# A change to a kernel

A Trainium2 kernel in raw Bass. Each change is traced through the code before it is run; then its result is given, and at the end why.

## The inputs

From the reference program:

~~~python
kernel_name = 'mk_perceiver_d1_seqx_r8_647c93'
~~~

The reference program's inputs, by name, type and shape:

~~~text
x: float32 [16, 32, 128]
ctx_1024: float32 [16, 512, 128]
L0_attn_wq: float32 [128, 128]
L0_attn_bq: float32 [128]
L0_attn_wkv: float32 [128, 64]
L0_attn_bkv: float32 [64]
L0_attn_wo: float32 [128, 128]
L0_attn_bo: float32 [128]
L0_attn_qn_w: float32 [8]
L0_attn_kn_w: float32 [8]
L0_ffn_gate_w: float32 [8, 128]
L0_ffn_rms_w: float32 [128]
L0_ffn_W1: float32 [8, 352, 128]
L0_ffn_W2: float32 [8, 352, 128]
L0_ffn_W3: float32 [8, 128, 352]
~~~

## The kernel

This version passes the check below. Parts that the changes do not touch are left out, as marked.

~~~python
from contextlib import ExitStack
import concourse.bass as bass
from concourse import mybir
F32 = mybir.dt.float32
F32R = mybir.dt.float32r
U32 = mybir.dt.uint32
ALU = mybir.AluOpType
ACT = mybir.ActivationFunctionType
AX_X = mybir.AxisListType.X
P = 128
LN_EPS, QK_EPS, RMS_EPS = 1e-5, 1e-8, 1e-6
GELU_CUBIC = 0.044715
GELU_SCALE = 0.7978845608028654
STAGE_SLOT = {
    "norm_x": 0, "latents_t": 1, "cross_scores": 2, "gelu_t": 3, "cross_out": 4,
    "norm_1": 5, "qkv": 6, "head_norm": 8, "scores": 8, "probs": 9, "values": 10, "project": 11,
    "norm_2": 12, "tokens_t": 13, "route": 14, "weights_t": 15,
}
SLOT_STRIDE = 2
FFN_START = 16
FFN_PER_SLOT = 3
SPLIT_START = 12
SPLITS_PER_SLOT = 2
RING = 4
SPLIT = 2
def bass_perceiver_block(nc, x, ctx_rows, ctx_cols, wqkv, bqkv, head_w, wo, bo, gate_w, rms_w, w12_d, w3,
                         ident, score_bias, batch_head_mask, value_mask, expert_ids, out):
    N, D = x.shape
    NB, S = ctx_cols.shape[1], ctx_cols.shape[2]
    T = N // NB
    BT = P // T
    NT = N // P
    SC = S // P
    NKV = value_mask.shape[1]
    KV = wqkv.shape[1] - D >> 1
    HD = KV // NKV
    QK = D + KV
    E = gate_w.shape[1]
    CHUNKS = w12_d.shape[2] // P
    DE = w12_d.shape[2] // E
    HALF = 2 * P
    TPH = HALF // P
    HALVES = N // HALF
    YW = KV + NKV
    plan = [(STAGE_SLOT[s] + SLOT_STRIDE * q, q, n, s) for q in range(NT) for n, s in enumerate(STAGE_SLOT)]
    for i in range(HALVES * CHUNKS):
        first = FFN_START + i // FFN_PER_SLOT
        plan.append((max(first, STAGE_SLOT["weights_t"] + 1 + SLOT_STRIDE * (TPH * (i // CHUNKS + 1) - 1)), NT, i, "expert"))
    for i in range(CHUNKS // SPLIT):
        plan.append((SPLIT_START + i // SPLITS_PER_SLOT, NT + 1, i, "split"))
    plan = [(s, n if s in ("expert", "split") else q) for _, q, n, s in sorted(plan)]
    BANKS = [
        {"cross_scores": "act_done", "scores": "pre_done"},
        {"gelu_t": "actT_done", "probs": "probsT_done", "weights_t": "w_bcast_done"},
        {"latents_t": "xnT0_done", "norm_1": "xn1T_rep_done", "tokens_t": "yT_hi_done"},
        {"cross_out": "x1_done", "qkv": "v_biased", "values": "y_heads_done", "project": "x2_done",
         "route": "logits_copied"},
    ]
    FREED_BY = {}
    for bank in BANKS:
        users = [(stage, q) for stage, q in plan if stage in bank]
        for (before, q0), user in zip(users, users[1:]):
            FREED_BY[user] = bank[before], (2 if before == "weights_t" else 1) * (q0 + 1)
    with ExitStack() as stack:
        def sb(name, shape, dt=F32):
            return stack.enter_context(nc.sbuf_tensor(name, shape, dt))
        def pb(name):
            return stack.enter_context(nc.psum_tensor(name, [P, 512], F32))
        def sem(name):
            return stack.enter_context(nc.semaphore(name))
# ... lines 71 to 73 left out
        wqkv_sb = sb("wqkv_sb", [P, QK + KV])
        bqkv_sb = sb("bqkv_sb", [P, QK + KV])
        head_sb = sb("head_sb", [P, QK])
# ... lines 77 to 81 left out
        w_bcast = ctx_c[:, 0:E, :]
        w3_sb = ctx_r[:, 0:2 * BT, :, :].rearrange("p b c d -> p (b c) d")[:, 0:CHUNKS, :]
        ident_sb = sb("ident_sb", [P, P])
        bias_sb = sb("bias_sb", [P, NKV, T])
        bh_mask = sb("bh_mask", [P, BT * NKV])
        v_mask = sb("v_mask", [P, NKV])
# ... lines 88 to 94 left out
        minus_half = sb("minus_half", [P, D // HD + NKV])
        xn = sb("xn", [P, 3, NT, D])
        xnT = sb("xnT", [P, 3, NT, P])
        xn1T_rep = sb("xn1T_rep", [P, 2, BT, NKV, T])
        gelu_rows = sb("gelu_rows", [P, 2, S])
        actT = sb("actT", [P, 2, SC, P])
        x1 = sb("x1", [P, NT, D])
        qk = sb("qk", [P, NT, QK])
        qk_sq = sb("qk_sq", [P, 2, QK])
        qk_ms = sb("qk_ms", [P, NT, QK // HD])
        qk_rs = sb("qk_rs", [P, NT, QK // HD])
        v_biased = sb("v_biased", [P, 2, BT, KV])
        v_all = sb("v_all", [P, NT, BT, YW])
        qkT = sb("qkT", [P, NT, QK])
        k_blocks = sb("k_blocks", [P, 2, BT * NKV, T])
        pre = sb("pre", [P, 2, BT * NKV, T])
        row_max = sb("row_max", [P, NT, BT * NKV])
        probs = sb("probs", [P, 2, BT * NKV, T])
# ... lines 113 to 129 left out
        w_first = sb("w_first", [P, NT, E])
        w_second = sb("w_second", [P, NT, E])
        w_full = sb("w_full", [P, NT, E])
        logit_sb = sb("logit_sb", [P, NT, E])
        ffn_t = sb("ffn_t", [P, 2, HALF])
        ffn_u = sb("ffn_u", [P, 2, HALF])
        ffn_v = sb("ffn_v", [P, 3, HALF])
        ffn_h = sb("ffn_h", [P, 3, HALF])
        combT = sb("combT", [P, HALVES, HALF])
        row_ps = pb("row_ps")
        wide_ps = pb("wide_ps")
        small_ps = pb("small_ps")
        outs_ps = pb("outs_ps")
        expert_ps = [pb(f"expert_ps{i}") for i in range(3)]
        comb_ps = pb("comb_ps")
        names = """x_in consts_in attn_in ffn_small_in w3_in
            minus_half_set
            stats0_done stats1_done stats2_done mean0_done mean1_done mean2_done var0_done var1_done var2_done
            rstd0_done rstd1_done rstd2_done xn0_done xn1_done xn2_done xnT0_ps xnT1_ps xnT0_done xnT1_done xn1T_rep_done
            h_done sq_done cubic_done th_done act_done actT_ps actT_done cross_done x1_done
            x1b_done head_w_done sums_set qkv_done qk_done qk_sq_done qk_sum_done qk_ms_done qk_rs_done
            v_biased v_done qk_scaled qk_ready qkT_done k_blocks_done s_done pre_done max_done centred_done
            probs_done probsT_ps probsT_done y_done inv_done y_heads_done yT_heads_done o_done x2_done
            rms_steps rms_done y_tok_done resid_done yT_ps yT_done yT_hi_done yT_lo_done
            logits_done logits_copied top_done top_id_done top_idf_done diff_done exp_done denom_done
            p1_done p2_done w_first_done w_second_done w_full_done w_ps w_bcast_done
            w_hi_done w_lo_done gates_ps tanh_done u_done expert_read h_piece_done h_whole_done down_done
            combT_done out_ps out_ready stored""".split()
        s = {n: sem(n) for n in names}
        w12_in = [sem(f"w12_in{n}") for n in range(RING)]
        ctx_in = [sem(f"ctx_in{q}") for q in range(NT)]
        block = stack.enter_context(nc.Block())
        def batches(q):
            return slice(BT * q, BT * q + BT)
        def tile(q):
            return slice(P * q, P * q + P)
        def half(h):
            return slice(HALF * h, HALF * h + HALF)
        def experts_of(c):
            at, found = 0, []
            while at < P:
                e = (c * P + at) // DE
                n = min((e + 1) * DE - c * P, P) - at
                n = min(n, {0: P, 64: 64}.get(at, 32))
                found.append((e, at, n))
                at += n
            return found
        PIECES = []
# ... lines 178 to 181 left out
        def h_ready(eng, i):
            whole, pieces = PIECES[i]
            if len(experts_of(i % CHUNKS)) == 1:
                eng.wait_ge(s["h_whole_done"], whole)
            else:
                eng.wait_ge(s["h_piece_done"], pieces)
        @block.sync
        def _(sp):
            sp.dma_start(x_sb[:], x.rearrange("(q p) d -> p q d", p=P)).then_inc(s["x_in"], 16)
            sp.dma_start(ident_sb[:], ident).then_inc(s["consts_in"], 16)
            for q in range(NT):
                sp.dma_start(ctx_c[:, batches(q), :], ctx_cols[:, batches(q), :]).then_inc(ctx_in[q], 16)
                sp.dma_start(ctx_r[:, batches(q), :, :], ctx_rows[:, batches(q), :, :]).then_inc(ctx_in[q], 16)
                if q == 0:
                    sp.dma_start(wqkv_sb[:], wqkv).then_inc(s["attn_in"], 16)
                    sp.dma_start(bqkv_sb[:], bqkv.partition_broadcast(P)).then_inc(s["attn_in"], 16)
                    sp.dma_start(head_sb[:], head_w.partition_broadcast(P)).then_inc(s["attn_in"], 16)
                    sp.dma_start(wo_sb[:], wo).then_inc(s["attn_in"], 16)
                    sp.dma_start(bo_sb[:], bo.partition_broadcast(P)).then_inc(s["attn_in"], 16)
                    sp.dma_start(bias_sb[:], score_bias).then_inc(s["attn_in"], 16)
                    sp.dma_start(bh_mask[:], batch_head_mask).then_inc(s["attn_in"], 16)
                    sp.dma_start(v_mask[:], value_mask).then_inc(s["attn_in"], 16)
                    sp.dma_start(gate_sb[:], gate_w).then_inc(s["ffn_small_in"], 16)
                    sp.dma_start(rms_sb[:], rms_w.partition_broadcast(P)).then_inc(s["ffn_small_in"], 16)
                    sp.dma_start(ids_sb[:], expert_ids.partition_broadcast(P)).then_inc(s["ffn_small_in"], 16)
            for n in range(CHUNKS // SPLIT):
                if n >= RING:
                    sp.wait_ge(s["w_lo_done"], n - RING + 1)
                sp.dma_start(w12[:, n % RING, :, :], w12_d[:, :, n * SPLIT * P:(n + 1) * SPLIT * P]).then_inc(w12_in[n % RING], 16)
                if n == RING - 1:
                    sp.wait_ge(s["cross_done"], 2)
                    sp.dma_start(w3_sb, w3).then_inc(s["w3_in"], 16)
            out_v = out.rearrange("(q p) d -> q p d", p=P)
            for q in range(NT):
                sp.wait_ge(s["out_ready"], q + 1)
                sp.dma_start(out_v[q], resid[:, q, :]).then_inc(s["stored"], 16)
            sp.wait_ge(s["stored"], 16 * NT)
        ATTN_IN, FFN_SMALL_IN = 16 * 8, 16 * 3
        @block.tensor
        def _(pe):
            pe.wait_ge(s["consts_in"], 16)
            def bank_free(stage, q):
                if (stage, q) in FREED_BY:
                    signal, count = FREED_BY[stage, q]
                    pe.wait_ge(s[signal], count)
            def transpose_rows(q, src, src_ready, done, stage):
                pe.wait_ge(src_ready, q + 1)
                bank_free(stage, q)
                pe.transpose(small_ps[:, 0:P], src, ident_sb[:]).then_inc(done, 1)
            def down(i):
                h, c = divmod(i, CHUNKS)
                h_ready(pe, i)
                if i == 0:
                    pe.wait_ge(s["w3_in"], 16)
                if c == 0 and h:
                    pe.wait_ge(s["combT_done"], h)
                pe.matmul(comb_ps[:, 0:HALF], w3_sb[:, c, :], ffn_h[:, i % 3, :],
                          start=(c == 0), stop=(c == CHUNKS - 1)).then_inc(s["down_done"], 1)
            for stage, q in plan:
                if stage == "latents_t":
                    transpose_rows(q, xn[:, 0, q, :], s["xn0_done"], s["xnT0_ps"], stage)
                elif stage == "cross_scores":
# ... lines 244 to 267 left out
                elif stage == "qkv":
                    pe.wait_ge(s["xnT1_done"], q + 1)
                    pe.wait_ge(s["attn_in"], ATTN_IN)
                    bank_free(stage, q)
                    pe.matmul(outs_ps[:, 0:QK], xnT[:, 1, q, :], wqkv_sb[:, 0:QK], start=True, stop=True)
                    pe.wait_ge(s["xn1T_rep_done"], q + 1)
                    for j in range(BT):
                        rows = xn1T_rep[:, q % 2, j, :, :].rearrange("p g t -> p (g t)")
                        mm = pe.matmul(outs_ps[:, QK + KV * j:QK + KV * j + KV], rows, wqkv_sb[:, QK:QK + KV],
                                       start=True, stop=True)
                    mm.then_inc(s["qkv_done"], 1)
                elif stage == "scores":
                    pe.wait_ge(s["k_blocks_done"], q + 1)
                    bank_free(stage, q)
                    pe.matmul(row_ps[:, :], qkT[:, q, 0:D], k_blocks[:, q % 2, :, :].rearrange("p a t -> p (a t)"),
# ... lines 283 to 304 left out
                elif stage == "route":
                    pe.wait_ge(s["yT_done"], q + 1)
                    pe.wait_ge(s["ffn_small_in"], FFN_SMALL_IN)
                    bank_free(stage, q)
                    pe.matmul(outs_ps[:, 0:E], yT[:, tile(q)], gate_sb[:], start=True, stop=True).then_inc(s["logits_done"], 1)
                elif stage == "weights_t":
                    pe.wait_ge(s["w_full_done"], q + 1)
                    for part in range(2):
                        if part == 0:
                            bank_free(stage, q)
                        else:
                            pe.wait_ge(s["w_bcast_done"], 2 * q + 1)
                        for k in range(E // 2):
                            e = part * (E // 2) + k
                            mm = pe.matmul(wide_ps[:, P * k:P * k + P], w_full[:, q, e:e + 1].broadcast_to([P, P]),
                                           ident_sb[:], start=True, stop=True)
                        mm.then_inc(s["w_ps"], 1)
                elif stage == "expert":
                    i = q
                    h, c = divmod(i, CHUNKS)
# ... lines 325 to 342 left out
            for q in range(NT):
# ... lines 344 to 349 left out
                pe.transpose(bank[:, 0:P], combT[:, q // TPH, P * (q % TPH):P * (q % TPH) + P],
                             ident_sb[:]).then_inc(s["out_ps"], 1)
        @block.scalar
        def _(act):
            for stage, q in plan:
                if stage == "latents_t":
                    act.wait_ge(s["xnT0_ps"], q + 1)
                    act.activation(xnT[:, 0, q, :], small_ps[:, 0:P], ACT.Copy).then_inc(s["xnT0_done"], 1)
                elif stage == "cross_scores":
                    act.wait_ge(s["h_done"], q + 1)
                    if q >= 2:
                        act.wait_ge(s["actT_ps"], q - 1)
                    act.activation(gelu_rows[:, q % 2, :], row_ps[:, :], ACT.Square).then_inc(s["sq_done"], 1)
                    act.wait_ge(s["cubic_done"], q + 1)
                    act.activation(gelu_rows[:, q % 2, :], gelu_rows[:, q % 2, :], ACT.Tanh,
                                   scale=GELU_SCALE * GELU_CUBIC).then_inc(s["th_done"], 1)
                elif stage == "gelu_t":
                    act.wait_ge(s["actT_ps"], q + 1)
# ... lines 368 to 371 left out
                elif stage == "norm_1":
                    act.wait_ge(s["xnT1_ps"], q + 1)
                    act.activation(xnT[:, 1, q, :], small_ps[:, 0:P], ACT.Copy).then_inc(s["xnT1_done"], 1)
                    if q >= 2:
                        act.wait_ge(s["qkv_done"], q - 1)
                    act.activation(xn1T_rep[:, q % 2, :, :, :],
                                   small_ps[:, 0:P].rearrange("p (b t) -> p b t", t=T).unsqueeze(2).broadcast_to([P, BT, NKV, T]),
                                   ACT.Copy).then_inc(s["xn1T_rep_done"], 1)
                elif stage == "scores":
                    act.wait_ge(s["centred_done"], q + 1)
                    if q >= 2:
                        act.wait_ge(s["probsT_ps"], q - 1)
# ... lines 384 to 393 left out
                    act.activation(yT_hi[:, tile(q)], small_ps[:, 0:P], ACT.Copy).then_inc(s["yT_hi_done"], 1)
                elif stage == "route":
                    act.wait_ge(s["diff_done"], q + 1)
                    act.activation(ratio[:, q:q + 1], diff[:, q:q + 1], ACT.Exp).then_inc(s["exp_done"], 1)
                elif stage == "weights_t":
                    for part in range(2):
                        e = part * (E // 2)
                        act.wait_ge(s["w_ps"], 2 * q + part + 1)
                        act.wait_ge(s["h_done"], 2)
                        act.activation(w_bcast[:, e:e + E // 2, tile(q)],
                                       wide_ps[:, :].rearrange("p (e t) -> p e t", t=P), ACT.Copy,
                                       scale=0.5).then_inc(s["w_bcast_done"], 1)
                elif stage == "split":
                    cols = slice(q * SPLIT * P, (q + 1) * SPLIT * P)
                    act.wait_ge(w12_in[q % RING], 16 * (q // RING + 1))
                    act.activation(w12_hi[:, :, cols], w12[:, q % RING, :, :], ACT.Copy).then_inc(s["w_hi_done"], 1)
                elif stage == "expert":
# ... lines 411 to 416 left out
                    h, c = divmod(i, CHUNKS)
                    if h and c == 1:
                        act.wait_ge(s["down_done"], CHUNKS * h)
                        act.activation(combT[:, h - 1, :], comb_ps[:, 0:HALF], ACT.Copy).then_inc(s["combT_done"], 1)
            act.wait_ge(s["down_done"], CHUNKS * HALVES)
            act.activation(combT[:, HALVES - 1, :], comb_ps[:, 0:HALF], ACT.Copy).then_inc(s["combT_done"], 1)
        @block.gpsimd
        def _(pool):
            pool.memset(minus_half[:], -0.5).then_inc(s["minus_half_set"], 1)
            pool.wait_ge(s["minus_half_set"], 1)
            def rsqrt_var(k, q):
                pool.wait_ge(s[f"var{k}_done"], q + 1)
                pool.tensor_tensor(rstd[:, k, q:q + 1], var_eps[:, k, q:q + 1], minus_half[:, 0:1],
                                   ALU.pow).then_inc(s[f"rstd{k}_done"], 1)
            for stage, q in plan:
                if stage == "norm_x":
                    rsqrt_var(0, q)
                elif stage == "cross_out":
                    rsqrt_var(1, q)
                    pool.wait_ge(s["x1_done"], q + 1)
                    pool.wait_ge(s["attn_in"], ATTN_IN)
                    pool.tensor_tensor(x1b[:, q, :], x1[:, q, :], bo_sb[:], ALU.add).then_inc(s["x1b_done"], 1)
                elif stage == "qkv":
                    pool.wait_ge(s["qk_ms_done"], q + 1)
                    pool.tensor_tensor(qk_rs[:, q, :], qk_ms[:, q, :], minus_half[:, 0:QK // HD],
                                       ALU.pow).then_inc(s["qk_rs_done"], 1)
                elif stage == "project":
                    rsqrt_var(2, q)
                    r, v, m = rstd[:, 2, q:q + 1], mean_var[:, 2, q, 1:2], [rms[:, q, k:k + 1] for k in range(4)]
                    pool.wait_ge(s["rstd2_done"], q + 1)
                    pool.tensor_tensor(m[0], r, r, ALU.mult).then_inc(s["rms_steps"], 1)
                    pool.wait_ge(s["rms_steps"], 3 * q + 1)
                    pool.tensor_tensor(m[1], m[0], v, ALU.mult).then_inc(s["rms_steps"], 1)
                    pool.wait_ge(s["rms_steps"], 3 * q + 2)
                    pool.tensor_scalar(m[2], m[1], RMS_EPS, None, ALU.add).then_inc(s["rms_steps"], 1)
                    pool.wait_ge(s["rms_steps"], 3 * q + 3)
                    pool.tensor_tensor(m[3], m[2], minus_half[:, 0:1], ALU.pow).then_inc(s["rms_done"], 1)
                elif stage == "norm_2":
                    pool.wait_ge(s["xn2_done"], q + 1)
                    pool.tensor_tensor(resid[:, q, :], x2[:, q, :], xn[:, 2, q, :], ALU.add).then_inc(s["resid_done"], 1)
                elif stage == "tokens_t":
                    pool.wait_ge(s["yT_hi_done"], q + 1)
                    pool.tensor_tensor(yT_lo[:, tile(q)], yT[:, tile(q)], yT_hi[:, tile(q)].bitcast(F32),
                                       ALU.subtract).then_inc(s["yT_lo_done"], 1)
                elif stage == "expert":
                    i = q
                    h, c = divmod(i, CHUNKS)
                    if len(experts_of(c)) > 1:
                        continue
                    pool.wait_ge(s["expert_read"], i + 1)
                    if c == 0:
                        pool.wait_ge(s["w_bcast_done"], 2 * TPH * (h + 1))
                    if i >= 3:
                        pool.wait_ge(s["down_done"], i - 2)
                    (e, _, _), = experts_of(c)
                    pool.tensor_tensor(ffn_h[:, i % 3, :], ffn_v[:, i % 3, :], w_bcast[:, e, half(h)],
                                       ALU.mult).then_inc(s["h_whole_done"], 1)
        @block.vector
        def _(dve):
            def row_stats(k, q, src):
                dve.bn_stats(stats[:, k, q, :], src).then_inc(s[f"stats{k}_done"], 1)
                dve.wait_ge(s[f"stats{k}_done"], q + 1)
                dve.bn_aggr(mean_var[:, k, q, :], stats[:, k, q, :]).then_inc(s[f"mean{k}_done"], 1)
                dve.wait_ge(s[f"mean{k}_done"], q + 1)
                dve.tensor_scalar(var_eps[:, k, q:q + 1], mean_var[:, k, q, 1:2], LN_EPS, None,
                                  ALU.add).then_inc(s[f"var{k}_done"], 1)
            def normalise(k, q, src):
                dve.wait_ge(s[f"rstd{k}_done"], q + 1)
                dve.tensor_scalar(xn[:, k, q, :], src, mean_var[:, k, q, 0:1], rstd[:, k, q:q + 1],
                                  ALU.subtract, ALU.mult).then_inc(s[f"xn{k}_done"], 1)
            dve.wait_ge(s["x_in"], 16)
            for stage, q in plan:
                if stage == "norm_x":
                    row_stats(0, q, x_sb[:, q, :])
                elif stage == "latents_t":
# ... lines 492 to 509 left out
                elif stage == "qkv":
                    if q == 0:
# ... lines 512 to 514 left out
                        dve.tensor_copy(v_all[:, :, :, KV:YW].rearrange("p q b g -> p (q b) g"),
                                        v_mask[:].unsqueeze(1).broadcast_to([P, NT * BT, NKV])).then_inc(s["sums_set"], 1)
                    dve.wait_ge(s["qkv_done"], q + 1)
                    dve.tensor_tensor(qk[:, q, :], outs_ps[:, 0:QK], bqkv_sb[:, 0:QK], ALU.add).then_inc(s["qk_done"], 1)
                    if q >= 2:
                        dve.wait_ge(s["v_done"], q - 1)
                    dve.tensor_tensor(v_biased[:, q % 2, :, :],
                                      outs_ps[:, QK:QK + BT * KV].rearrange("p (b v) -> p b v", v=KV),
                                      bqkv_sb[:, QK:QK + KV].unsqueeze(1).broadcast_to([P, BT, KV]),
                                      ALU.add).then_inc(s["v_biased"], 1)
                    dve.wait_ge(s["qk_done"], q + 1)
                    dve.tensor_tensor(qk_sq[:, q % 2, :], qk[:, q, :], qk[:, q, :], ALU.mult).then_inc(s["qk_sq_done"], 1)
                    dve.wait_ge(s["qk_sq_done"], q + 1)
                    dve.tensor_reduce(qk_ms[:, q, :], qk_sq[:, q % 2, :].rearrange("p (h d) -> p h d", d=HD),
                                      AX_X, ALU.add).then_inc(s["qk_sum_done"], 1)
                    dve.wait_ge(s["qk_sum_done"], q + 1)
                    dve.tensor_scalar(qk_ms[:, q, :], qk_ms[:, q, :], 1.0 / HD, QK_EPS, ALU.mult,
                                      ALU.add).then_inc(s["qk_ms_done"], 1)
                    dve.wait_ge(s["v_biased"], q + 1)
                    dve.wait_ge(s["sums_set"], 1)
                    dve.tensor_tensor(v_all[:, q, :, 0:KV].rearrange("p b (g d) -> p b g d", g=NKV),
                                      v_biased[:, q % 2, :, :].rearrange("p b (g d) -> p b g d", g=NKV),
                                      v_mask[:].unsqueeze(1).unsqueeze(3).broadcast_to([P, BT, NKV, HD]),
                                      ALU.mult).then_inc(s["v_done"], 1)
                elif stage == "head_norm":
                    dve.wait_ge(s["qk_rs_done"], q + 1)
                    dve.wait_ge(s["head_w_done"], 1)
                    heads = qk[:, q, :].rearrange("p (h d) -> p h d", d=HD)
                    dve.tensor_tensor(heads, heads, qk_rs[:, q, :].unsqueeze(2).broadcast_to([P, QK // HD, HD]),
                                      ALU.mult).then_inc(s["qk_scaled"], 1)
                    dve.wait_ge(s["qk_scaled"], q + 1)
                    dve.tensor_tensor(qk[:, q, :], qk[:, q, :], head_sb[:], ALU.mult).then_inc(s["qk_ready"], 1)
                    dve.wait_ge(s["qk_ready"], q + 1)
                    dve.transpose(qkT[:, q, :], qk[:, q, :]).then_inc(s["qkT_done"], 1)
                    dve.wait_ge(s["qkT_done"], q + 1)
                    if q >= 2:
                        dve.wait_ge(s["s_done"], q - 1)
                    dve.tensor_tensor(k_blocks[:, q % 2, :, :],
                                      qkT[:, q, D:QK].unsqueeze(1).broadcast_to([P, BT * NKV, T]),
                                      bh_mask[:].unsqueeze(2).broadcast_to([P, BT * NKV, T]),
                                      ALU.mult).then_inc(s["k_blocks_done"], 1)
                elif stage == "scores":
# ... lines 557 to 564 left out
                    dve.tensor_reduce(row_max[:, q, :], pre[:, q % 2, :, :], AX_X, ALU.max).then_inc(s["max_done"], 1)
                    dve.wait_ge(s["max_done"], q + 1)
                    dve.tensor_tensor(pre[:, q % 2, :, :], pre[:, q % 2, :, :],
                                      row_max[:, q, :].unsqueeze(2).broadcast_to([P, BT * NKV, T]),
                                      ALU.subtract).then_inc(s["centred_done"], 1)
                elif stage == "values":
                    y = outs_ps[:, 0:BT * YW].rearrange("p (b n) -> p b n", n=YW)
                    dve.wait_ge(s["y_done"], q + 1)
                    dve.reciprocal(inv_sum[:, q, :, :], y[:, :, KV:YW]).then_inc(s["inv_done"], 1)
                    dve.wait_ge(s["inv_done"], q + 1)
                    dve.tensor_tensor(y_heads[:, q, :, :].rearrange("p b (g d) -> p b g d", g=NKV),
# ... lines 576 to 583 left out
                    dve.tensor_tensor(x2[:, q, :], outs_ps[:, 0:D], x1b[:, q, :], ALU.add).then_inc(s["x2_done"], 1)
# ... lines 585 to 593 left out
                elif stage == "route":
                    one = slice(q, q + 1)
                    dve.wait_ge(s["logits_done"], q + 1)
                    dve.tensor_copy(logit_sb[:, q, :], outs_ps[:, 0:E]).then_inc(s["logits_copied"], 1)
# ... lines 598 to 601 left out
                    dve.max_index(top_id[:, q, :], top[:, q, :], logit_sb[:, q, :]).then_inc(s["top_id_done"], 1)
                    dve.wait_ge(s["top_id_done"], q + 1)
                    dve.tensor_copy(top_idf[:, q, :], top_id[:, q, 0:2]).then_inc(s["top_idf_done"], 1)
                    dve.wait_ge(s["exp_done"], q + 1)
                    dve.tensor_scalar(denom[:, one], ratio[:, one], 1.0, None, ALU.add).then_inc(s["denom_done"], 1)
                    dve.wait_ge(s["denom_done"], q + 1)
                    dve.reciprocal(p_first[:, one], denom[:, one]).then_inc(s["p1_done"], 1)
                    dve.wait_ge(s["p1_done"], q + 1)
                    dve.tensor_tensor(p_second[:, one], ratio[:, one], p_first[:, one], ALU.mult).then_inc(s["p2_done"], 1)
# ... lines 611 to 614 left out
                    dve.tensor_scalar(w_second[:, q, :], ids_sb[:], top_idf[:, q, 1:2], p_second[:, one],
                                      ALU.is_equal, ALU.mult).then_inc(s["w_second_done"], 1)
                    dve.wait_ge(s["w_first_done"], q + 1)
                    dve.wait_ge(s["w_second_done"], q + 1)
                    dve.tensor_tensor(w_full[:, q, :], w_first[:, q, :], w_second[:, q, :], ALU.add).then_inc(s["w_full_done"], 1)
                elif stage == "split":
                    cols = slice(q * SPLIT * P, (q + 1) * SPLIT * P)
                    dve.wait_ge(s["w_hi_done"], q + 1)
                    dve.tensor_tensor(w12_lo[:, :, cols], w12[:, q % RING, :, :], w12_hi[:, :, cols].bitcast(F32),
                                       ALU.subtract).then_inc(s["w_lo_done"], 1)
                elif stage == "expert":
# ... lines 626 to 634 left out
                    h, c = divmod(i, CHUNKS)
                    if len(experts_of(c)) > 1:
                        dve.wait_ge(s["expert_read"], i + 1)
                        dve.wait_ge(s["w_bcast_done"], 2 * TPH * (h + 1))
                        if i >= 3:
                            dve.wait_ge(s["down_done"], i - 2)
                        for e, at, n in experts_of(c):
# ... lines 642 to 648 left out
def kernel(x, ctx_1024, L0_attn_wq, L0_attn_bq, L0_attn_wkv, L0_attn_bkv, L0_attn_wo, L0_attn_bo,
# ... lines 650 to 654 left out
    NB, T, D = x.shape
    S = ctx.shape[1]
    HD = L0_attn_qn_w.shape[0]
    H = D // HD
    KV = L0_attn_wkv.shape[1] // 2
    NKV = KV // HD
    REP = H // NKV
    E, DE = L0_ffn_W1.shape[:2]
    BT = P // T
    f32 = np.float32
    def grouped(a):
        a = np.asarray(a)
        return a.reshape(a.shape[:-1] + (NKV, REP, HD)).swapaxes(-3, -2).reshape(a.shape)
    part = np.arange(P)
# ... lines 669 to 674 left out
    arrays = {
# ... lines 676 to 680 left out
        "head_w": np.concatenate([np.tile(np.asarray(L0_attn_qn_w), H), np.tile(np.asarray(L0_attn_kn_w), NKV)]),
# ... lines 682 to 695 left out
    args = [nc.dram_tensor(n, a.shape, F32, kind="ExternalInput").ap() for n, a in arrays.items()]
    args.append(nc.dram_tensor("out_0", (NB * T, D), F32, kind="ExternalOutput").ap())
# ... lines 698 to 701 left out
~~~

## The check

Each version is built for the chip and then run in the instruction-level simulator with its race detector on. The run must end, and the outputs must be finite and agree with the reference within bounds. A version can fail by a data race, a semaphore race, a deadlock, NaN or inf, wrong values, a read of memory that it has not written, or a refusal by the build. The simulator fills memory that was never written with NaN and refuses most reads of bytes that still belong to an earlier tile. The race detector takes semaphore waits and drains, with what follows from them, as order. Queue order serves between TensorE's matmuls and transposes, except in the row-tile case below; on another engine it does not order a compute instruction's write after an earlier compute instruction's read, whatever the distance. It also counts as data races, when nothing orders them, two engines on one PSUM bank and 32-partition quadrant, reads included; two matmuls from different row tiles of one tiling mode into one bank and quadrant; and two Pool instructions in which different Q7 cores both read or both write the same 16 partitions, the cores being counted from each operand's start partition. A wait on an engine's compute instruction covers its earlier compute instructions. Most reads of SBUF or PSUM bytes last written under another tensor's name are refused, padding included.

## Change 1, to the kernel above

~~~diff
--- before.py
+++ after.py
@@ -12,11 +12,18 @@
 GELU_CUBIC = 0.044715
 GELU_SCALE = 0.7978845608028654
 STAGE_SLOT = {
-    "norm_x": 0, "latents_t": 1, "cross_scores": 2, "gelu_t": 3, "cross_out": 4,
-    "norm_1": 5, "qkv": 6, "head_norm": 8, "scores": 8, "probs": 9, "values": 10, "project": 11,
-    "norm_2": 12, "tokens_t": 13, "route": 14, "weights_t": 15,
+    "tensor": {"latents_t": 1, "cross_scores": 2, "gelu_t": 3, "cross_out": 4, "norm_1": 5, "qkv": 6, "scores": 8,
+               "probs": 9, "values": 10, "project": 11, "tokens_t": 13, "route": 14, "weights_t": 15},
+    "vector": {"norm_x": 0, "latents_t": 1, "cross_scores": 2, "gelu_t": 3, "cross_out": 4, "norm_1": 5, "qkv": 6,
+               "head_norm": 8, "scores": 8, "value_rows": 9, "values": 10, "project": 11, "norm_2": 12,
+               "route": 14, "route_weights": 14.5, "weights_t": 15},
+    "scalar": {"latents_t": 1, "cross_scores": 2, "gelu_tanh": 2.1, "gelu_t": 3, "norm_1": 5, "scores": 8, "probs": 9,
+               "tokens_t": 13, "route": 14},
+    "gpsimd": {"norm_x": 0, "cross_out": 4, "cross_bias": 4.1, "qkv": 6, "project": 11, "norm_2": 12, "tokens_t": 13},
+    "sync": {"values_copy": 7, "load_w3": 7.5, "weights_copy": 16},
 }
 SLOT_STRIDE = 2
+FFN_AFTER_TILE = 17
 FFN_START = 16
 FFN_PER_SLOT = 3
 SPLIT_START = 12
@@ -42,25 +49,27 @@
     TPH = HALF // P
     HALVES = N // HALF
     YW = KV + NKV
-    plan = [(STAGE_SLOT[s] + SLOT_STRIDE * q, q, n, s) for q in range(NT) for n, s in enumerate(STAGE_SLOT)]
-    for i in range(HALVES * CHUNKS):
-        first = FFN_START + i // FFN_PER_SLOT
-        plan.append((max(first, STAGE_SLOT["weights_t"] + 1 + SLOT_STRIDE * (TPH * (i // CHUNKS + 1) - 1)), NT, i, "expert"))
-    for i in range(CHUNKS // SPLIT):
-        plan.append((SPLIT_START + i // SPLITS_PER_SLOT, NT + 1, i, "split"))
-    plan = [(s, n if s in ("expert", "split") else q) for _, q, n, s in sorted(plan)]
+    def plan(engine):
+        work = [(slot + SLOT_STRIDE * q, 0, q, stage) for stage, slot in STAGE_SLOT[engine].items() for q in range(NT)]
+        for i in range(HALVES * CHUNKS):
+            last_tile = TPH * (i // CHUNKS + 1) - 1
+            slot = max(FFN_START + i / FFN_PER_SLOT, FFN_AFTER_TILE + SLOT_STRIDE * last_tile)
+            work.append((slot, 1, i, "expert"))
+        for i in range(CHUNKS // SPLIT):
+            work.append((SPLIT_START + i / SPLITS_PER_SLOT, 2, i, "split"))
+        return [(stage, n) for _, _, n, stage in sorted(work)]
     BANKS = [
         {"cross_scores": "act_done", "scores": "pre_done"},
-        {"gelu_t": "actT_done", "probs": "probsT_done", "weights_t": "w_bcast_done"},
-        {"latents_t": "xnT0_done", "norm_1": "xn1T_rep_done", "tokens_t": "yT_hi_done"},
-        {"cross_out": "x1_done", "qkv": "v_biased", "values": "y_heads_done", "project": "x2_done",
-         "route": "logits_copied"},
+        {"gelu_t": "actT_done", "probs": "probsT_done"},
+        {"latents_t": "xnT0_done", "norm_1": "xnT1_done", "tokens_t": "yT_hi_done"},
+        {"cross_out": "x1_done", "qkv": "qk_done", "values": "y_heads_done", "project": "x2_done",
+         "route": "logits_copied", "weights_t": "wT_done"},
     ]
     FREED_BY = {}
     for bank in BANKS:
-        users = [(stage, q) for stage, q in plan if stage in bank]
+        users = [(stage, q) for stage, q in plan("tensor") if stage in bank]
         for (before, q0), user in zip(users, users[1:]):
-            FREED_BY[user] = bank[before], (2 if before == "weights_t" else 1) * (q0 + 1)
+            FREED_BY[user] = bank[before], q0 + 1
     with ExitStack() as stack:
         def sb(name, shape, dt=F32):
             return stack.enter_context(nc.sbuf_tensor(name, shape, dt))
@@ -95,15 +104,14 @@
         minus_half = sb("minus_half", [P, D // HD + NKV])
         xn = sb("xn", [P, 3, NT, D])
         xnT = sb("xnT", [P, 3, NT, P])
-        xn1T_rep = sb("xn1T_rep", [P, 2, BT, NKV, T])
         gelu_rows = sb("gelu_rows", [P, 2, S])
         actT = sb("actT", [P, 2, SC, P])
         x1 = sb("x1", [P, NT, D])
-        qk = sb("qk", [P, NT, QK])
+        qk = sb("qk", [P, NT, QK + KV])
         qk_sq = sb("qk_sq", [P, 2, QK])
         qk_ms = sb("qk_ms", [P, NT, QK // HD])
         qk_rs = sb("qk_rs", [P, NT, QK // HD])
-        v_biased = sb("v_biased", [P, 2, BT, KV])
+        v_rep = sb("v_rep", [P, NT, BT, KV])
         v_all = sb("v_all", [P, NT, BT, YW])
         qkT = sb("qkT", [P, NT, QK])
         k_blocks = sb("k_blocks", [P, 2, BT * NKV, T])
@@ -130,6 +138,7 @@
         w_first = sb("w_first", [P, NT, E])
         w_second = sb("w_second", [P, NT, E])
         w_full = sb("w_full", [P, NT, E])
+        wT = sb("wT", [E, NT, P])
         logit_sb = sb("logit_sb", [P, NT, E])
         ffn_t = sb("ffn_t", [P, 2, HALF])
         ffn_u = sb("ffn_u", [P, 2, HALF])
@@ -145,19 +154,23 @@
         names = """x_in consts_in attn_in ffn_small_in w3_in
             minus_half_set
             stats0_done stats1_done stats2_done mean0_done mean1_done mean2_done var0_done var1_done var2_done
-            rstd0_done rstd1_done rstd2_done xn0_done xn1_done xn2_done xnT0_ps xnT1_ps xnT0_done xnT1_done xn1T_rep_done
+            rstd0_done rstd1_done rstd2_done xn0_done xn1_done xn2_done xnT0_ps xnT1_ps xnT0_done xnT1_done
             h_done sq_done cubic_done th_done act_done actT_ps actT_done cross_done x1_done
             x1b_done head_w_done sums_set qkv_done qk_done qk_sq_done qk_sum_done qk_ms_done qk_rs_done
-            v_biased v_done qk_scaled qk_ready qkT_done k_blocks_done s_done pre_done max_done centred_done
+            v_done qk_scaled qk_ready qkT_done k_blocks_done s_done pre_done max_done centred_done
             probs_done probsT_ps probsT_done y_done inv_done y_heads_done yT_heads_done o_done x2_done
             rms_steps rms_done y_tok_done resid_done yT_ps yT_done yT_hi_done yT_lo_done
             logits_done logits_copied top_done top_id_done top_idf_done diff_done exp_done denom_done
-            p1_done p2_done w_first_done w_second_done w_full_done w_ps w_bcast_done
+            p1_done p2_done w_first_done w_second_done w_full_done wT_ps wT_done w_stored v_stored
             w_hi_done w_lo_done gates_ps tanh_done u_done expert_read h_piece_done h_whole_done down_done
             combT_done out_ps out_ready stored""".split()
         s = {n: sem(n) for n in names}
+        v_rep_in = [sem(f"v_rep_in{q}") for q in range(NT)]
+        w_bcast_in = [sem(f"w_bcast_in{q}") for q in range(NT)]
         w12_in = [sem(f"w12_in{n}") for n in range(RING)]
         ctx_in = [sem(f"ctx_in{q}") for q in range(NT)]
+        v_dram = nc.dram_tensor("v_dram", (NT, BT, T, KV), F32, kind="Internal").ap()
+        w_dram = nc.dram_tensor("w_dram", (NT, E, P), F32, kind="Internal").ap()
         block = stack.enter_context(nc.Block())
         def batches(q):
             return slice(BT * q, BT * q + BT)
@@ -204,13 +217,31 @@
                     sp.dma_start(gate_sb[:], gate_w).then_inc(s["ffn_small_in"], 16)
                     sp.dma_start(rms_sb[:], rms_w.partition_broadcast(P)).then_inc(s["ffn_small_in"], 16)
                     sp.dma_start(ids_sb[:], expert_ids.partition_broadcast(P)).then_inc(s["ffn_small_in"], 16)
-            for n in range(CHUNKS // SPLIT):
-                if n >= RING:
-                    sp.wait_ge(s["w_lo_done"], n - RING + 1)
+            def load_w12(n):
                 sp.dma_start(w12[:, n % RING, :, :], w12_d[:, :, n * SPLIT * P:(n + 1) * SPLIT * P]).then_inc(w12_in[n % RING], 16)
-                if n == RING - 1:
-                    sp.wait_ge(s["cross_done"], 2)
-                    sp.dma_start(w3_sb, w3).then_inc(s["w3_in"], 16)
+            for n in range(RING):
+                load_w12(n)
+            for stage, q in plan("sync"):
+                if stage == "values_copy":
+                    sp.wait_ge(s["qk_done"], q + 1)
+                    sp.dma_start(v_dram[q].rearrange("b t v -> (b t) v"), qk[:, q, QK:QK + KV]).then_inc(s["v_stored"], 16)
+                    sp.wait_ge(s["v_stored"], 16 * (q + 1))
+                    for g in range(NKV):
+                        sp.dma_start(v_rep[T * g:T * g + T, q, :, :],
+                                     v_dram[q].rearrange("b t v -> t b v")).then_inc(v_rep_in[q], 16)
+                elif stage == "load_w3":
+                    if q == 0:
+                        sp.wait_ge(s["cross_done"], 2)
+                        sp.dma_start(w3_sb, w3).then_inc(s["w3_in"], 16)
+                elif stage == "split" and q + RING < CHUNKS // SPLIT:
+                    sp.wait_ge(s["w_lo_done"], q + 1)
+                    load_w12(q + RING)
+                elif stage == "weights_copy":
+                    sp.wait_ge(s["wT_done"], q + 1)
+                    sp.dma_start(w_dram[q], wT[:, q, :]).then_inc(s["w_stored"], 16)
+                    sp.wait_ge(s["w_stored"], 16 * (q + 1))
+                    sp.wait_ge(s["h_done"], 2)
+                    sp.dma_start(w_bcast[:, :, tile(q)], w_dram[q].partition_broadcast(P)).then_inc(w_bcast_in[q], 16)
             out_v = out.rearrange("(q p) d -> q p d", p=P)
             for q in range(NT):
                 sp.wait_ge(s["out_ready"], q + 1)
@@ -237,7 +268,7 @@
                     pe.wait_ge(s["combT_done"], h)
                 pe.matmul(comb_ps[:, 0:HALF], w3_sb[:, c, :], ffn_h[:, i % 3, :],
                           start=(c == 0), stop=(c == CHUNKS - 1)).then_inc(s["down_done"], 1)
-            for stage, q in plan:
+            for stage, q in plan("tensor"):
                 if stage == "latents_t":
                     transpose_rows(q, xn[:, 0, q, :], s["xn0_done"], s["xnT0_ps"], stage)
                 elif stage == "cross_scores":
@@ -269,13 +300,8 @@
                     pe.wait_ge(s["xnT1_done"], q + 1)
                     pe.wait_ge(s["attn_in"], ATTN_IN)
                     bank_free(stage, q)
-                    pe.matmul(outs_ps[:, 0:QK], xnT[:, 1, q, :], wqkv_sb[:, 0:QK], start=True, stop=True)
-                    pe.wait_ge(s["xn1T_rep_done"], q + 1)
-                    for j in range(BT):
-                        rows = xn1T_rep[:, q % 2, j, :, :].rearrange("p g t -> p (g t)")
-                        mm = pe.matmul(outs_ps[:, QK + KV * j:QK + KV * j + KV], rows, wqkv_sb[:, QK:QK + KV],
-                                       start=True, stop=True)
-                    mm.then_inc(s["qkv_done"], 1)
+                    pe.matmul(outs_ps[:, 0:QK + KV], xnT[:, 1, q, :], wqkv_sb[:], start=True,
+                              stop=True).then_inc(s["qkv_done"], 1)
                 elif stage == "scores":
                     pe.wait_ge(s["k_blocks_done"], q + 1)
                     bank_free(stage, q)
@@ -309,16 +335,8 @@
                     pe.matmul(outs_ps[:, 0:E], yT[:, tile(q)], gate_sb[:], start=True, stop=True).then_inc(s["logits_done"], 1)
                 elif stage == "weights_t":
                     pe.wait_ge(s["w_full_done"], q + 1)
-                    for part in range(2):
-                        if part == 0:
-                            bank_free(stage, q)
-                        else:
-                            pe.wait_ge(s["w_bcast_done"], 2 * q + 1)
-                        for k in range(E // 2):
-                            e = part * (E // 2) + k
-                            mm = pe.matmul(wide_ps[:, P * k:P * k + P], w_full[:, q, e:e + 1].broadcast_to([P, P]),
-                                           ident_sb[:], start=True, stop=True)
-                        mm.then_inc(s["w_ps"], 1)
+                    bank_free(stage, q)
+                    pe.transpose(outs_ps[0:E, 0:P], w_full[:, q, :], ident_sb[:]).then_inc(s["wT_ps"], 1)
                 elif stage == "expert":
                     i = q
                     h, c = divmod(i, CHUNKS)
@@ -351,7 +369,7 @@
                              ident_sb[:]).then_inc(s["out_ps"], 1)
         @block.scalar
         def _(act):
-            for stage, q in plan:
+            for stage, q in plan("scalar"):
                 if stage == "latents_t":
                     act.wait_ge(s["xnT0_ps"], q + 1)
                     act.activation(xnT[:, 0, q, :], small_ps[:, 0:P], ACT.Copy).then_inc(s["xnT0_done"], 1)
@@ -360,6 +378,7 @@
                     if q >= 2:
                         act.wait_ge(s["actT_ps"], q - 1)
                     act.activation(gelu_rows[:, q % 2, :], row_ps[:, :], ACT.Square).then_inc(s["sq_done"], 1)
+                elif stage == "gelu_tanh":
                     act.wait_ge(s["cubic_done"], q + 1)
                     act.activation(gelu_rows[:, q % 2, :], gelu_rows[:, q % 2, :], ACT.Tanh,
                                    scale=GELU_SCALE * GELU_CUBIC).then_inc(s["th_done"], 1)
@@ -372,11 +391,6 @@
                 elif stage == "norm_1":
                     act.wait_ge(s["xnT1_ps"], q + 1)
                     act.activation(xnT[:, 1, q, :], small_ps[:, 0:P], ACT.Copy).then_inc(s["xnT1_done"], 1)
-                    if q >= 2:
-                        act.wait_ge(s["qkv_done"], q - 1)
-                    act.activation(xn1T_rep[:, q % 2, :, :, :],
-                                   small_ps[:, 0:P].rearrange("p (b t) -> p b t", t=T).unsqueeze(2).broadcast_to([P, BT, NKV, T]),
-                                   ACT.Copy).then_inc(s["xn1T_rep_done"], 1)
                 elif stage == "scores":
                     act.wait_ge(s["centred_done"], q + 1)
                     if q >= 2:
@@ -395,14 +409,6 @@
                 elif stage == "route":
                     act.wait_ge(s["diff_done"], q + 1)
                     act.activation(ratio[:, q:q + 1], diff[:, q:q + 1], ACT.Exp).then_inc(s["exp_done"], 1)
-                elif stage == "weights_t":
-                    for part in range(2):
-                        e = part * (E // 2)
-                        act.wait_ge(s["w_ps"], 2 * q + part + 1)
-                        act.wait_ge(s["h_done"], 2)
-                        act.activation(w_bcast[:, e:e + E // 2, tile(q)],
-                                       wide_ps[:, :].rearrange("p (e t) -> p e t", t=P), ACT.Copy,
-                                       scale=0.5).then_inc(s["w_bcast_done"], 1)
                 elif stage == "split":
                     cols = slice(q * SPLIT * P, (q + 1) * SPLIT * P)
                     act.wait_ge(w12_in[q % RING], 16 * (q // RING + 1))
@@ -417,9 +423,9 @@
                     h, c = divmod(i, CHUNKS)
                     if h and c == 1:
                         act.wait_ge(s["down_done"], CHUNKS * h)
-                        act.activation(combT[:, h - 1, :], comb_ps[:, 0:HALF], ACT.Copy).then_inc(s["combT_done"], 1)
+                        act.activation(combT[:, h - 1, :], comb_ps[:, 0:HALF], ACT.Copy, scale=0.5).then_inc(s["combT_done"], 1)
             act.wait_ge(s["down_done"], CHUNKS * HALVES)
-            act.activation(combT[:, HALVES - 1, :], comb_ps[:, 0:HALF], ACT.Copy).then_inc(s["combT_done"], 1)
+            act.activation(combT[:, HALVES - 1, :], comb_ps[:, 0:HALF], ACT.Copy, scale=0.5).then_inc(s["combT_done"], 1)
         @block.gpsimd
         def _(pool):
             pool.memset(minus_half[:], -0.5).then_inc(s["minus_half_set"], 1)
@@ -428,11 +434,12 @@
                 pool.wait_ge(s[f"var{k}_done"], q + 1)
                 pool.tensor_tensor(rstd[:, k, q:q + 1], var_eps[:, k, q:q + 1], minus_half[:, 0:1],
                                    ALU.pow).then_inc(s[f"rstd{k}_done"], 1)
-            for stage, q in plan:
+            for stage, q in plan("gpsimd"):
                 if stage == "norm_x":
                     rsqrt_var(0, q)
                 elif stage == "cross_out":
                     rsqrt_var(1, q)
+                elif stage == "cross_bias":
                     pool.wait_ge(s["x1_done"], q + 1)
                     pool.wait_ge(s["attn_in"], ATTN_IN)
                     pool.tensor_tensor(x1b[:, q, :], x1[:, q, :], bo_sb[:], ALU.add).then_inc(s["x1b_done"], 1)
@@ -465,7 +472,8 @@
                         continue
                     pool.wait_ge(s["expert_read"], i + 1)
                     if c == 0:
-                        pool.wait_ge(s["w_bcast_done"], 2 * TPH * (h + 1))
+                        for t in range(TPH * h, TPH * (h + 1)):
+                            pool.wait_ge(w_bcast_in[t], 16)
                     if i >= 3:
                         pool.wait_ge(s["down_done"], i - 2)
                     (e, _, _), = experts_of(c)
@@ -485,7 +493,7 @@
                 dve.tensor_scalar(xn[:, k, q, :], src, mean_var[:, k, q, 0:1], rstd[:, k, q:q + 1],
                                   ALU.subtract, ALU.mult).then_inc(s[f"xn{k}_done"], 1)
             dve.wait_ge(s["x_in"], 16)
-            for stage, q in plan:
+            for stage, q in plan("vector"):
                 if stage == "norm_x":
                     row_stats(0, q, x_sb[:, q, :])
                 elif stage == "latents_t":
@@ -515,37 +523,25 @@
                         dve.tensor_copy(v_all[:, :, :, KV:YW].rearrange("p q b g -> p (q b) g"),
                                         v_mask[:].unsqueeze(1).broadcast_to([P, NT * BT, NKV])).then_inc(s["sums_set"], 1)
                     dve.wait_ge(s["qkv_done"], q + 1)
-                    dve.tensor_tensor(qk[:, q, :], outs_ps[:, 0:QK], bqkv_sb[:, 0:QK], ALU.add).then_inc(s["qk_done"], 1)
-                    if q >= 2:
-                        dve.wait_ge(s["v_done"], q - 1)
-                    dve.tensor_tensor(v_biased[:, q % 2, :, :],
-                                      outs_ps[:, QK:QK + BT * KV].rearrange("p (b v) -> p b v", v=KV),
-                                      bqkv_sb[:, QK:QK + KV].unsqueeze(1).broadcast_to([P, BT, KV]),
-                                      ALU.add).then_inc(s["v_biased"], 1)
+                    dve.tensor_tensor(qk[:, q, :], outs_ps[:, 0:QK + KV], bqkv_sb[:], ALU.add).then_inc(s["qk_done"], 1)
                     dve.wait_ge(s["qk_done"], q + 1)
-                    dve.tensor_tensor(qk_sq[:, q % 2, :], qk[:, q, :], qk[:, q, :], ALU.mult).then_inc(s["qk_sq_done"], 1)
+                    dve.tensor_tensor(qk_sq[:, q % 2, :], qk[:, q, 0:QK], qk[:, q, 0:QK], ALU.mult).then_inc(s["qk_sq_done"], 1)
                     dve.wait_ge(s["qk_sq_done"], q + 1)
                     dve.tensor_reduce(qk_ms[:, q, :], qk_sq[:, q % 2, :].rearrange("p (h d) -> p h d", d=HD),
                                       AX_X, ALU.add).then_inc(s["qk_sum_done"], 1)
                     dve.wait_ge(s["qk_sum_done"], q + 1)
                     dve.tensor_scalar(qk_ms[:, q, :], qk_ms[:, q, :], 1.0 / HD, QK_EPS, ALU.mult,
                                       ALU.add).then_inc(s["qk_ms_done"], 1)
-                    dve.wait_ge(s["v_biased"], q + 1)
-                    dve.wait_ge(s["sums_set"], 1)
-                    dve.tensor_tensor(v_all[:, q, :, 0:KV].rearrange("p b (g d) -> p b g d", g=NKV),
-                                      v_biased[:, q % 2, :, :].rearrange("p b (g d) -> p b g d", g=NKV),
-                                      v_mask[:].unsqueeze(1).unsqueeze(3).broadcast_to([P, BT, NKV, HD]),
-                                      ALU.mult).then_inc(s["v_done"], 1)
                 elif stage == "head_norm":
                     dve.wait_ge(s["qk_rs_done"], q + 1)
                     dve.wait_ge(s["head_w_done"], 1)
-                    heads = qk[:, q, :].rearrange("p (h d) -> p h d", d=HD)
+                    heads = qk[:, q, 0:QK].rearrange("p (h d) -> p h d", d=HD)
                     dve.tensor_tensor(heads, heads, qk_rs[:, q, :].unsqueeze(2).broadcast_to([P, QK // HD, HD]),
                                       ALU.mult).then_inc(s["qk_scaled"], 1)
                     dve.wait_ge(s["qk_scaled"], q + 1)
-                    dve.tensor_tensor(qk[:, q, :], qk[:, q, :], head_sb[:], ALU.mult).then_inc(s["qk_ready"], 1)
+                    dve.tensor_tensor(qk[:, q, 0:QK], qk[:, q, 0:QK], head_sb[:], ALU.mult).then_inc(s["qk_ready"], 1)
                     dve.wait_ge(s["qk_ready"], q + 1)
-                    dve.transpose(qkT[:, q, :], qk[:, q, :]).then_inc(s["qkT_done"], 1)
+                    dve.transpose(qkT[:, q, :], qk[:, q, 0:QK]).then_inc(s["qkT_done"], 1)
                     dve.wait_ge(s["qkT_done"], q + 1)
                     if q >= 2:
                         dve.wait_ge(s["s_done"], q - 1)
@@ -567,6 +563,13 @@
                     dve.tensor_tensor(pre[:, q % 2, :, :], pre[:, q % 2, :, :],
                                       row_max[:, q, :].unsqueeze(2).broadcast_to([P, BT * NKV, T]),
                                       ALU.subtract).then_inc(s["centred_done"], 1)
+                elif stage == "value_rows":
+                    dve.wait_ge(v_rep_in[q], 16 * NKV)
+                    dve.wait_ge(s["sums_set"], 1)
+                    dve.tensor_tensor(v_all[:, q, :, 0:KV].rearrange("p b (g d) -> p b g d", g=NKV),
+                                      v_rep[:, q, :, :].rearrange("p b (g d) -> p b g d", g=NKV),
+                                      v_mask[:].unsqueeze(1).unsqueeze(3).broadcast_to([P, BT, NKV, HD]),
+                                      ALU.mult).then_inc(s["v_done"], 1)
                 elif stage == "values":
                     y = outs_ps[:, 0:BT * YW].rearrange("p (b n) -> p b n", n=YW)
                     dve.wait_ge(s["y_done"], q + 1)
@@ -602,6 +605,8 @@
                     dve.max_index(top_id[:, q, :], top[:, q, :], logit_sb[:, q, :]).then_inc(s["top_id_done"], 1)
                     dve.wait_ge(s["top_id_done"], q + 1)
                     dve.tensor_copy(top_idf[:, q, :], top_id[:, q, 0:2]).then_inc(s["top_idf_done"], 1)
+                elif stage == "route_weights":
+                    one = slice(q, q + 1)
                     dve.wait_ge(s["exp_done"], q + 1)
                     dve.tensor_scalar(denom[:, one], ratio[:, one], 1.0, None, ALU.add).then_inc(s["denom_done"], 1)
                     dve.wait_ge(s["denom_done"], q + 1)
@@ -617,6 +622,9 @@
                     dve.wait_ge(s["w_first_done"], q + 1)
                     dve.wait_ge(s["w_second_done"], q + 1)
                     dve.tensor_tensor(w_full[:, q, :], w_first[:, q, :], w_second[:, q, :], ALU.add).then_inc(s["w_full_done"], 1)
+                elif stage == "weights_t":
+                    dve.wait_ge(s["wT_ps"], q + 1)
+                    dve.tensor_copy(wT[:, q, :], outs_ps[0:E, 0:P]).then_inc(s["wT_done"], 1)
                 elif stage == "split":
                     cols = slice(q * SPLIT * P, (q + 1) * SPLIT * P)
                     dve.wait_ge(s["w_hi_done"], q + 1)
@@ -635,7 +643,8 @@
                     h, c = divmod(i, CHUNKS)
                     if len(experts_of(c)) > 1:
                         dve.wait_ge(s["expert_read"], i + 1)
-                        dve.wait_ge(s["w_bcast_done"], 2 * TPH * (h + 1))
+                        for t in range(TPH * h, TPH * (h + 1)):
+                            dve.wait_ge(w_bcast_in[t], 16)
                         if i >= 3:
                             dve.wait_ge(s["down_done"], i - 2)
                         for e, at, n in experts_of(c):
~~~

### Trace

1. Hunks in diff order.
   - `STAGE_SLOT` becomes one table per engine; `FFN_AFTER_TILE = 17` is added.
   - `plan(engine)` replaces the list, with fractional slots and key (slot, class, index, stage).
   - `BANKS`: `weights_t` moves from `wide_ps` to `outs_ps`, freed by `wT_done`; `qkv` is freed by `qk_done` and `norm_1` by `xnT1_done`.
   - SBUF: `xn1T_rep` and `v_biased` go; `qk` widens to QK+KV; `v_rep` and `wT` are new.
   - Semaphores: four old ones go; `wT_ps`, `wT_done`, `w_stored`, `v_stored`, `v_rep_in[q]` and `w_bcast_in[q]` come. DRAM scratch `v_dram` and `w_dram` are added.
   - Sync: planned loop with `values_copy`, `load_w3`, `split`, `weights_copy`.
   - Tensor: one qkv matmul; one transpose of `w_full`.
   - Scalar: `gelu_tanh` split off, replication and `weights_t` removed, `scale=0.5` moved to `combT`.
   - Gpsimd: `cross_bias` split off; expert waits on `w_bcast_in`.
   - Vector: wide bias add, `value_rows`, `route_weights`, `weights_t`, expert waits.

2. Sizes. `row_ps` holds P×512 scores as BT·NKV·T, and P = BT·T, so NKV = 4. The value DMAs fill T·g..T·g+T for four g, so T = 32 and BT = 4 fit 128 partitions. The old `E // 2` blocks of 128 columns filled 512, so E = 8. The `w_bcast` columns lie inside S = 512, so NT is at most 4; NT = 4 is used below. D = 128 and KV = 64 are taken as a plausible fit (QK = 192; the old row was 448 columns), giving a 256-column new matmul, 1 KiB of a 2 KiB bank.

3. Are the values the same? Old row g·T+t, batch j was token j·T+t times the V weights plus `bqkv_sb[:, QK:QK + KV]`. Now `qk[:, q, QK:QK + KV]` holds that row with the same bias, `v_dram[q]` stores it by (b t), and `"b t v -> t b v"` lands on partition T·g+t, column j. The mapping is identical.

4. Is the bounce ordered? Sync waits `qk_done` q+1, stores, then `sp.wait_ge(s["v_stored"], 16 * (q + 1))` before the four reads. The Trainium skill's DMA page says a dependent DMA needs the full completion count; no second store is in flight at that wait, so 16, 32, 48, 64 are unambiguous. The four loads raise `v_rep_in[q]` to 64 and `dve.wait_ge(v_rep_in[q], 16 * NKV)` asks for all 64. The count closes it.

5. Does `head_norm` overwrite bytes the store still reads? It now writes `qk[:, q, 0:QK]`, columns 0..191, while the store reads 192..255. `dve.transpose` also takes 0:QK, and `qk_sq` has width QK. Disjoint.

6. Does PE see `v_all` only after the later write? The write moved from qkv to `value_rows`, behind `centred_done`. The `values` stage of PE is in lines left out (kernel); `v_done` still follows the write, and no printed line contradicts a wait on it. An unseen wait decides nothing here.

7. The `outs_ps` bank. At slot 14 PE runs route 0, then values 2; at 14.5 the vector runs `route_weights` 0; at 15 PE runs weights_t 0, then project 2. FREED_BY makes weights_t 0 wait `y_heads_done` 3 and project 2 wait `wT_done` 1. The vector reaches these in the same key order: route 0, values 2, route_weights 0, weights_t 0, project 2. Each freeing signal follows the only reader shown. For qkv, `qk_done` follows the sole add reading 256 columns. No conflict.

8. `small_ps` freed by `xnT1_done`: the replicating copy that read it later is gone, so the remaining reader is the copy that raises `xnT1_done`. `wide_ps` keeps gelu_t and probs with their own signals. The final transposes choose a bank in lines left out; their operand `combT` comes after the expert work, hence after the `wT` copies.

9. Legality of the new transpose. `w_full[:, q, :]` is [128, 8], the identity [128, 128], the output [8, 128] fp32 in PSUM at partition 0. It computes in.T @ identity, so row e holds the weights of expert e. The vector copy reads PSUM and writes SBUF `wT` [8, 4, 128], all 8 rows, before the DMA.

10. Does `w_bcast` arrive safely? Sync waits `wT_done`, stores 8×128, waits `w_stored` 16(q+1), then `h_done` 2, then broadcasts. `w_bcast` is a view of `ctx_c` batches 0..7, which cross_scores 0 and 1 use; the h_done wait that guarded the removed Activation write is kept. The source [8, 128] with a broadcast leading axis matches [128, 8, 128]. Pool at h=0 waits tiles 0, 1 and at h=1 tiles 2, 3; the vector waits the same set. Each semaphore has one DMA, so 16 is complete.

11. Is the factor 0.5 lost? It leaves `w_bcast` and enters both `combT` copies, `combT[:, h - 1, :]` and the last one. The down matmul is linear, so the product is kept.

12. Deadlock through different plans? Sync runs copy 0 (7), w3 (7.5, needs cross_out 1 at slot 6), copies 1 and 2 (9, 11), splits 0 and 1 (12, 12.5), copy 3 (13), later splits, then weights_copy 16, 18, 20, 22. `value_rows` sit at 9, 11, 13, 15, each two slots after its copy. Split 0 waits `w_lo_done` 1, which the vector makes at slot 12 needing only earlier copies. The load for split q+4 is issued two slots before its use, after the old contents of that ring entry were read.

13. Experts: half 0 begins at max(16, 17+2) = 19, after weights_copy 1 at 18; half 1 not before 23, after weights_copy 3 at 22. weights_copy 2 at 20 needs `wT_done` 3 at key (19, class 0), ahead of the experts at (19, class 1). All engines share the same fractional expert keys, so no pair is reversed.

14. `gelu_tanh` at 2.1+2q is fed by vector work at slot 2+2q. Could Activation stop between them? The tightest case is q=3: scores 0 (8), cross_scores 3 (8), gelu_tanh 3 (8.1), with nothing between, and splits start at 12. `cross_bias` at 4.1 only delays `x1b` until slot 11's use. The tie head_norm/scores at slot 8 sorts alphabetically into the needed order.

15. Space: removed 4 + 2 KiB, added 1 (`qk`) + 4 (`v_rep`) + 2 (`wT`) KiB per partition, a net 1 KiB. Semaphores grow by about eight, to around 110 to 120; the core has 256, of which some are reserved.

16. Weighing: no fault follows from the printed lines. The riskiest new access is the broadcast into `w_bcast` over `ctx_c`, closed by `sp.wait_ge(s["h_done"], 2)` and by the `w_bcast_in[t]` waits; the remaining doubt is the unprinted wait of PE for `v_done`. The forecast is that this version passes.

Verdict before the run: it passes the check (chance of passing: 84 in 100).

### Result

The version passed the check.

## Why change 1 passed

A near version failed with a semaphore race:

~~~text
SemaphoreRace: Pool (I-1202) waits for semaphore $186 w_bcast_in >= 32, which can be met by SP (I-125) (incremented it to 16), SP (I-130) (incremented it to 32) and also by SP (I-130) (incremented it to 32), SP (I-135) (incremented it to 48): on hardware the wait may pass after either.
~~~

From that version to this one (the hunks that bear on the fault; 2 others are left out):

~~~diff
--- before.py
+++ after.py
@@ -158,12 +158,14 @@
             h_done sq_done cubic_done th_done act_done actT_ps actT_done cross_done x1_done
             x1b_done head_w_done sums_set qkv_done qk_done qk_sq_done qk_sum_done qk_ms_done qk_rs_done
-            v_rep_in v_done qk_scaled qk_ready qkT_done k_blocks_done s_done pre_done max_done centred_done
+            v_done qk_scaled qk_ready qkT_done k_blocks_done s_done pre_done max_done centred_done
             probs_done probsT_ps probsT_done y_done inv_done y_heads_done yT_heads_done o_done x2_done
             rms_steps rms_done y_tok_done resid_done yT_ps yT_done yT_hi_done yT_lo_done
             logits_done logits_copied top_done top_id_done top_idf_done diff_done exp_done denom_done
-            p1_done p2_done w_first_done w_second_done w_full_done wT_ps wT_done w_stored w_bcast_in v_stored
+            p1_done p2_done w_first_done w_second_done w_full_done wT_ps wT_done w_stored v_stored
             w_hi_done w_lo_done gates_ps tanh_done u_done expert_read h_piece_done h_whole_done down_done
             combT_done out_ps out_ready stored""".split()
         s = {n: sem(n) for n in names}
+        v_rep_in = [sem(f"v_rep_in{q}") for q in range(NT)]
+        w_bcast_in = [sem(f"w_bcast_in{q}") for q in range(NT)]
         w12_in = [sem(f"w12_in{n}") for n in range(RING)]
         ctx_in = [sem(f"ctx_in{q}") for q in range(NT)]
@@ -240,5 +242,5 @@
                     sp.wait_ge(s["w_stored"], 16 * (q + 1))
                     sp.wait_ge(s["h_done"], 2)
-                    sp.dma_start(w_bcast[:, :, tile(q)], w_dram[q].partition_broadcast(P)).then_inc(s["w_bcast_in"], 16)
+                    sp.dma_start(w_bcast[:, :, tile(q)], w_dram[q].partition_broadcast(P)).then_inc(w_bcast_in[q], 16)
             out_v = out.rearrange("(q p) d -> q p d", p=P)
             for q in range(NT):
@@ -471,5 +473,6 @@
                     pool.wait_ge(s["expert_read"], i + 1)
                     if c == 0:
-                        pool.wait_ge(s["w_bcast_in"], 16 * TPH * (h + 1))
+                        for t in range(TPH * h, TPH * (h + 1)):
+                            pool.wait_ge(w_bcast_in[t], 16)
                     if i >= 3:
                         pool.wait_ge(s["down_done"], i - 2)
@@ -641,5 +644,6 @@
                     if len(experts_of(c)) > 1:
                         dve.wait_ge(s["expert_read"], i + 1)
-                        dve.wait_ge(s["w_bcast_in"], 16 * TPH * (h + 1))
+                        for t in range(TPH * h, TPH * (h + 1)):
+                            dve.wait_ge(w_bcast_in[t], 16)
                         if i >= 3:
                             dve.wait_ge(s["down_done"], i - 2)
~~~

The riskiest place is the DRAM bounce of the expert weights. For each tile, Sync waits only for `wT_done`, `w_stored` and `h_done` before it sends the broadcast into `w_bcast`. For tiles 1 and 2 no printed line makes it wait for an earlier broadcast to land, or for Pool to use one: `weights_t` 2, at key (19, class 0), still comes before the first expert. Broadcasts 0, 1 and 2 can therefore be in flight together.

The near version counted them all on one semaphore: `pool.wait_ge(s["w_bcast_in"], 16 * TPH * (h + 1))`. At h = 0 this is 32. The message names that wait and says that I-125 with I-130 can meet it, and also I-130 with I-135, which takes the count to 48. So 32 does not prove that tiles 0 and 1 have arrived.

The deciding rule is in the message and in the Trainium skill's DMA page: two DMAs in flight that share a semaphore can fill each other's count, so a wait for less than their total does not show which of them has landed.

Here each tile has `w_bcast_in[q]`, raised by one DMA, and Pool and Vector both run `for t in range(TPH * h, TPH * (h + 1))` with a wait for 16. Only that tile's complete transfer can supply 16. On a chip the shared count could let Pool multiply by stale bytes (not run).

The trace in hindsight. The forecast was right. Step 10 decided it: "Each semaphore has one DMA, so 16 is complete", with step 4 closing the count of 64 for the four value loads of a tile in the same way. The trace did not say that broadcasts overlap.

Step 2 is false in "KV = 64": `qkT[:, q, D:QK]` is broadcast to a last dimension T = 32, so KV = 32. With D = 128, QK is 160, the old row 288 and the new matmul 192 columns, 768 bytes.

Step 5's "columns 0..191" and "192..255" become 0..159 and 160..191, still disjoint. Step 7's "256 columns" is likewise 192; its order of the bank is not affected. Step 15's "net 1 KiB" is false: 4 + 1 KiB go, 0.5 + 2 + 2 KiB come, so SBUF shrinks by 0.5 KiB.

Steps 6, 12 and 14 rested partly on left-out lines; the pass settles their doubts for the simulator.

To carry over. When a change replaces an engine's copy with per-tile DMAs that may be in flight together, check that each wait's count can come only from the transfers it needs; while they are in flight together, a running total on one shared semaphore need not show which tile landed.
